# A change to a kernel

A Trainium2 kernel in raw Bass. Each change is traced through the code before it is run; then its result is given, and at the end why.

## The inputs

From the reference program:

~~~python
kernel_name = 'mk_dlrm_tower_d1_rec_r8_269da2'
~~~

The reference program's inputs, by name, type and shape:

~~~text
dense_ctx: float32 [512, 16]
ids: int32 [512, 39]
tbl_0: float32 [12500, 16]
tbl_1: float32 [125000, 16]
tbl_2: float32 [125000, 16]
tbl_3: float32 [125000, 16]
tbl_4: float32 [1250, 16]
tbl_5: float32 [12500, 16]
tbl_6: float32 [12500, 16]
tbl_7: float32 [12500, 16]
tbl_8: float32 [1250, 16]
tbl_9: float32 [125000, 16]
tbl_10: float32 [1000, 16]
tbl_11: float32 [1250, 16]
tbl_12: float32 [1250, 16]
tbl_13: float32 [12500, 16]
tbl_14: float32 [12500, 16]
tbl_15: float32 [1250, 16]
tbl_16: float32 [12500, 16]
tbl_17: float32 [1000, 16]
tbl_18: float32 [1000, 16]
tbl_19: float32 [125000, 16]
tbl_20: float32 [1250, 16]
tbl_21: float32 [12500, 16]
tbl_22: float32 [12500, 16]
tbl_23: float32 [12500, 16]
tbl_24: float32 [1250, 16]
tbl_25: float32 [12500, 16]
tbl_26: float32 [1000, 16]
tbl_27: float32 [1000, 16]
tbl_28: float32 [1000, 16]
tbl_29: float32 [12500, 16]
tbl_30: float32 [1000, 16]
tbl_31: float32 [1250, 16]
tbl_32: float32 [1250, 16]
tbl_33: float32 [125000, 16]
tbl_34: float32 [1000, 16]
tbl_35: float32 [1000, 16]
tbl_36: float32 [1250, 16]
tbl_37: float32 [125000, 16]
tbl_38: float32 [1250, 16]
W_top1: float32 [400, 512]
b_top1: float32 [512]
W_top2: float32 [512, 256]
b_top2: float32 [256]
W_top3: float32 [256, 1]
L0_rec_f0: float32 [1521, 128]
L0_rec_f1: float32 [4992, 128]
L0_rec_f2: float32 [4992, 128]
~~~

## The kernel

This version passes the check below. Parts that the changes do not touch are left out, as marked.

~~~python
from contextlib import ExitStack
import concourse.bass as bass
from concourse import mybir
F32 = mybir.dt.float32
F32R = mybir.dt.float32r
I32 = mybir.dt.int32
ALU = mybir.AluOpType
ACT = mybir.ActivationFunctionType
AX_X = mybir.AxisListType.X
P = 128
NF = 39
D = 16
M = 128
NB = 512
NCHUNK = NB // P
GROUPS = 4
TILES = 4
BT = P // D
BG = BT * TILES
COLS = BG * D
TPC = GROUPS * TILES
# ... lines 22 to 33 stand in the diff
NBANK = len(KIND)
SLOTS = TILES * NBANK
WIDTH = [min(FB, NF - FB * j) for j in range(NBANK)]
YB = 4
STT = sum(w for w, k in zip(WIDTH, KIND) if k == "D")
MUL = sum(w for w, k in zip(WIDTH, KIND) if k == "A")
NA = KIND.count("A")
ADDS = NA
# ... lines 42 to 52 stand in the diff
GRAM = 9
L3_SLOT, L3_STEP = 12, 7
KEEP_Z2_SLOT = 10
Z3_SLOT = 17
# ... lines 57 to 63 left out
N1, N2 = H1 // P, H2 // P
ND = 16
def stt_count(tile, j):
    return tile * STT + sum(w for w, k in zip(WIDTH[:j + 1], KIND) if k == "D")
# ... lines 68 to 74 stand in the diff
        def sb(name, shape, dt=F32):
            return ctx.enter_context(nc.sbuf_tensor(name, shape, dt))
        def psum(name, shape):
            return ctx.enter_context(nc.psum_tensor(name, shape, F32))
        def sem(name):
            return ctx.enter_context(nc.semaphore(name))
# ... lines 81 to 96 stand in the diff
        c_hi = sb("c_hi", [P, 2, COLS], F32R)
        c_lo = sb("c_lo", [P, 2, COLS], F32R)
        scaled = sb("scaled", [P, 2, NA, FB * M])
        flat = scaled[:].rearrange("p u a m -> p (u a m)")
        wab = flat[:, 0:2 * ZB * M].rearrange("p (o k m) -> p o k m", o=2, m=M)
        ws = flat[:, 2 * ZB * M:3 * ZB * M].rearrange("p (k m) -> p k m", m=M)
        psumg = sb("psumg", [P, 2, FB * M])
        part = sb("part", [P, 2, 4, M])
        half = sb("half", [P, 2, 2, M])
        cur2 = sb("cur2", [P, 2, M])
        cur2_hi = sb("cur2_hi", [P, 2, M], F32R)
        cur2_lo = sb("cur2_lo", [P, 2, M], F32R)
        xd = sb("xd", [P, 2, HALF, BT, 2, NF + 1], F32R)
# ... lines 110 to 121 left out
        dn = sb("dn", [P, NCHUNK, ND])
# ... lines 123 to 126 left out
        y_ps = psum("y_ps", [P, YB, FB * M])
        t_ps = psum("t_ps", [P, 2, COLS])
        c_ps = psum("c_ps", [P, COLS])
        m_ps = psum("m_ps", [P, COLS])
# ... lines 131 to 133 left out
        w1_in = sem("w1_in")
        w2_in = sem("w2_in")
        top_in = sem("top_in")
# ... lines 137 to 143 stand in the diff
        w1_high = sem("w1_high")
        w1_low = sem("w1_low")
        turned = sem("turned")
# ... lines 147 to 155 stand in the diff
        c_high = sem("c_high")
        c_low = sem("c_low")
        z1_sum = sem("z1_sum")
# ... lines 159 to 167 left out
        x_low = sem("x_low")
        xd_zero = sem("xd_zero")
        xd_ready = [sem("xd_first"), sem("xd_second")]
# ... lines 171 to 176 left out
        def wait(eng, s, n):
            if not isinstance(n, int) or n > 0:
                eng.wait_ge(s, n)
        def turn1_count(chunk, piece):
            early_group = 0 if isinstance(chunk, int) and chunk == 0 else 1
# ... lines 182 to 203 stand in the diff
                        yield (wab[row:row + n, 0:orders, kb, :],
                               bass.AP(tensor=f0.tensor, offset=f0.offset + first * M,
                                       ap=[[(NF + 1) * M, n], [(second - first) * M if k else M, orders],
                                           [1, M]]))
                        lo += n
# ... lines 209 to 211 left out
        def _(sp):
            def spread(c, h):
                q, t = divmod(h * HALF, TILES)
                if isinstance(c, int) and c == 0 and h < 2:
                    sp.wait_ge(x_low, 1)
                wait(sp, gram_ready, c * TPC + HALF * (h - 1))
                for b in range(BT):
                    rows = slice(b * D, (b + 1) * D)
                    sp.dma_start(xd[rows, h % 2, :, b, :, :].bitcast(F32),
                                 xhl[rows, q, t:t + HALF, :, :].bitcast(F32)).then_inc(xd_ready[h % 2], 16)
            sp.dma_start(ids_sb[:], ids[0:P]).then_inc(ids_in, 16)
            sp.dma_start(ident[:], identity).then_inc(ident_in, 16)
            sp.dma_start(gs[:, 0:NF, :],
                         f1.rearrange("(f g) m -> g f m", g=P)).then_inc(w1_in, 16)
            sp.dma_start(dn[:], dense_ctx.rearrange("(c p) n -> p c n", p=P)).then_inc(dense_in, 16)
            sp.wait_ge(pairs_zero, 1)
            for to, of in pair_list:
                sp.dma_start(to, of).then_inc(pairs_in, 16)
            sp.dma_start(w2[:], f2.rearrange("(f g) m -> g f m", g=P)).then_inc(w2_in, 16)
            sp.dma_start(wt1[:], w_top1[0:3 * M, :].rearrange("(k p) n -> p k n", p=P)).then_inc(top_in, 16)
            sp.dma_start(wt1d[:], w_top1[3 * M:3 * M + ND, :]).then_inc(top_in, 16)
            sp.dma_start(wt2[:], w_top2.rearrange("(k p) n -> p k n", p=P)).then_inc(top_in, 16)
# ... lines 234 to 246 stand in the diff
            def gather(feats):
                for f in feats:
                    nc.gpsimd.indirect_dma_start(
                        xg[:, f, :], None, tables[f],
# ... lines 251 to 265 stand in the diff
                        tile = c * TPC + q * TILES + t
                        u = t % 2
                        n = q * TILES + t
                        counts = FIRST_GATHERS if first else GATHERS
                        feats = () if last else range(sum(counts[:n]), sum(counts[:n + 1]))
                        behind = [feats[len(feats) * i // ADDS:len(feats) * (i + 1) // ADDS]
                                  for i in range(ADDS)] if n else [()] * (ADDS - 1) + [feats]
                        for a in range(1, NA):
                            pool.wait_ge(mul_done, tile * MUL + FB * (a + 1))
                            wait(pool, add_done, tile * ADDS + a - 1)
                            prev = scaled[:, u, 0, :] if a == 1 else psumg[:, (a - 1) % 2, :]
                            nc.gpsimd.tensor_tensor(psumg[:, a % 2, :], prev, scaled[:, u, a, :],
                                                    ALU.add).then_inc(add_done, 1)
                            gather(behind[a - 1])
                        pool.wait_ge(add_done, tile * ADDS + ADDS - 1)
                        wait(pool, cur2_ready, tile - 1)
                        if q == 0 and t == 0 and not last:
                            pool.wait_ge(ids_in, 16 * (c + 2))
                            pool.wait_ge(turned, turn1_count(c, 3))
                        g = psumg[:, (NA - 1) % 2, :].rearrange("p (h m) -> p h m", m=2 * M)
                        nc.gpsimd.tensor_tensor(
                            part[:, u, 2:4, :].rearrange("p h m -> p (h m)"),
                            g[:, 0, :], g[:, 1, :], ALU.add).then_inc(add_done, 1)
                        gather(behind[-1])
            chunk(0, first=True)
            with pool.Fori(1, NCHUNK - 1) as c:
                chunk(c)
            chunk(NCHUNK - 1, last=True)
        @block.scalar
        def _(act):
            def turned_dense():
                act.wait_ge(turned, 1)
# ... lines 298 to 329 stand in the diff
            def cur2_high_out(tile, u):
                act.wait_ge(cur2_ready, tile + 1)
                wait(act, gram_ready, tile - 1)
                nc.scalar.copy(cur2_hi[:, u, :], cur2[:, u, :]).then_inc(cur2_high, 1)
            def keep_z1(c):
                act.wait_ge(z1_sum, GROUPS * (c + 1))
                nc.scalar.copy(z1m[:], z1[:]).then_inc(z1_kept, 1)
            def gram_read(tile, b0):
                act.wait_ge(gram_ready, tile + 1)
                nc.scalar.copy(gs[:, :, b0:b0 + BT],
                               m_ps[:, 0:BT * (NF + 1)].rearrange("p (b f) -> p f b", f=NF + 1)
                               ).then_inc(gram_out, 1)
            def keep_z2(c):
                act.wait_ge(gram_out, TPC * (c + 1))
                nc.scalar.copy(z2m[:], gs[:, NF, :]).then_inc(z2_kept, 1)
            def z3_out(c):
                act.wait_ge(tail_ready, 4 * c + 1)
                nc.scalar.copy(z3m[:], m_ps[:, 0:P]).then_inc(tail_out, 1)
            def h1_out(c, of=m_ps[:]):
                act.wait_ge(tail_ready, 4 * c + 2)
                for n in range(N1):
                    last = nc.scalar.activation(h1s[:, n, :], of[:, n * P:(n + 1) * P], ACT.Relu,
                                                bias=b1[:, n:n + 1])
                last.then_inc(tail_out, 1)
            def h2_out(c):
                act.wait_ge(tail_ready, 4 * c + 3)
                for n in range(N2):
                    last = nc.scalar.activation(h2s[:, n, :], m_ps[:, n * P:(n + 1) * P], ACT.Relu,
                                                bias=b2[:, n:n + 1])
                last.then_inc(tail_out, 1)
            def y_read(c):
                act.wait_ge(tail_ready, 4 * c + 4)
                nc.scalar.copy(ysb[:, bass.ds(c * P, P)], m_ps[0:1, 0:P]).then_inc(tail_out, 1)
            def send(c):
                act.wait_ge(tail_out, 4 * c + 4)
                act.dma_start(out_rows[:, bass.ds(c * P, P)], ysb[:, bass.ds(c * P, P)]).then_inc(y_out, 16)
            def load_ids(c):
                act.dma_start(ids_sb[:], ids[bass.ds(c * P, P)]).then_inc(ids_in, 16)
            def multiply(tile, q, t, j):
                a = KIND[:j].count("A")
                act.wait_ge(y_ready, tile * NBANK + j + 1)
                wait(act, add_done, (tile - 2) * ADDS + max(a, 1))
                for i in range(FB):
                    f = FB * j + i
                    nc.scalar.activation(
                        scaled[:, t % 2, a, i * M:(i + 1) * M],
                        y_ps[:, (t * NBANK + j) % YB, i * M:(i + 1) * M], ACT.Copy,
                        scale=xs[:, q, t, f:f + 1]).then_inc(mul_done, 1)
            turned_dense()
# ... lines 379 to 398 stand in the diff
                    for s in range(SLOTS):
                        t, j = divmod(s, NBANK)
                        tile = c * TPC + q * TILES + t
                        if q == 0 and s == 0 and not last:
                            load_ids(c + 1)
                        if q == GROUPS - 1 and s == KEEP_Z1_SLOT:
                            keep_z1(c)
                        if KIND[j] == "A":
                            multiply(tile, q, t, j)
                        if j == 0 and not (first and q == 0 and t < 2):
# ... lines 409 to 426 stand in the diff
                            cur2_high_out(tile - 1, (t + 1) % 2)
                        if not first:
                            if q == 0 and s == KEEP_Z2_SLOT:
                                keep_z2(c - 1)
                            if q == 0 and s == Z3_SLOT:
                                z3_out(c - 1)
                            if q == 0 and s == H1_SLOT:
                                h1_out(c - 1)
                            if q == 0 and s == H2_SLOT:
                                h2_out(c - 1)
                            if q == 1 and s == Y_SLOT:
                                y_read(c - 1)
                                send(c - 1)
            chunk(0, first=True)
            with act.Fori(1, NCHUNK - 1) as c:
                chunk(c)
            c = NCHUNK - 1
            chunk(c, last=True)
            gram_read(NCHUNK * TPC - 2, P - 2 * BT)
            cur2_high_out(NCHUNK * TPC - 1, 1)
            gram_read(NCHUNK * TPC - 1, P - BT)
            keep_z2(c)
            z3_out(c)
            h1_out(c, t_ps[:, 0, :])
            h2_out(c)
            y_read(c)
# ... lines 453 to 478 stand in the diff
                nc.vector.tensor_tensor(c_lo[:, u, :], c_ps[:], c_hi[:, u, :].bitcast(F32),
                                        ALU.subtract).then_inc(c_low, 1)
            def z1_out(g, q, kept):
                dve.wait_ge(l1_step, (g + 1) * ZB)
                wait(dve, z1_kept, kept)
                nc.vector.tensor_reduce(z1[:, q * BG:(q + 1) * BG],
                                        c_ps[:].rearrange("m (b d) -> m b d", d=D), AX_X,
                                        ALU.add).then_inc(z1_sum, 1)
            def accumulate(tile, q, t, j):
                dve.wait_ge(y_ready, tile * NBANK + j + 1)
                done = stt_count(0, j) - WIDTH[j]
                for i in range(WIDTH[j]):
                    n = done + i
                    f = FB * j + i
                    y = y_ps[:, (t * NBANK + j) % YB, i * M:(i + 1) * M]
                    to = part[:, t % 2, n % 2, :]
                    x = xs[:, q, t, f:f + 1]
                    if n < 2:
                        wait(dve, half_done, tile - 1)
                        nc.vector.tensor_scalar(to, y, x, None, ALU.mult).then_inc(stt_done, 1)
                    else:
                        dve.wait_ge(stt_done, tile * STT + n - 1)
                        nc.vector.scalar_tensor_tensor(out=to, in0=y, scalar=x, in1=to, op0=ALU.mult,
                                                       op1=ALU.add).then_inc(stt_done, 1)
            def finish(tile, u):
                dve.wait_ge(stt_done, (tile + 1) * STT)
                dve.wait_ge(add_done, (tile + 1) * ADDS)
                nc.vector.tensor_tensor(half[:, u, :, :], part[:, u, 0:2, :], part[:, u, 2:4, :],
                                        ALU.add).then_inc(half_done, 1)
                dve.wait_ge(half_done, tile + 1)
                wait(dve, gram_ready, tile - 1)
                nc.vector.tensor_tensor(cur2[:, u, :], half[:, u, 0, :], half[:, u, 1, :],
                                        ALU.add).then_inc(cur2_ready, 1)
            def cur2_low_out(tile, u):
                dve.wait_ge(cur2_high, tile + 1)
                nc.vector.tensor_tensor(cur2_lo[:, u, :], cur2[:, u, :], cur2_hi[:, u, :].bitcast(F32),
                                        ALU.subtract).then_inc(cur2_low, 1)
            nc.vector.memset(xd[:].bitcast(F32), 0.0).then_inc(xd_zero, 1)
# ... lines 517 to 556 stand in the diff
                            z1_out(c * GROUPS + q, q, c)
                        if j == FINISH and not (first and q == 0 and t == 0):
                            finish(tile - 1, (t + 1) % 2)
                        if j == FINISH_LOW and not (first and q == 0 and t == 0):
                            cur2_low_out(tile - 1, (t + 1) % 2)
            chunk(0, first=True)
            with dve.Fori(1, NCHUNK - 1) as c:
                chunk(c)
            chunk(NCHUNK - 1, last=True)
            finish(NCHUNK * TPC - 1, 1)
# ... lines 567 to 592 stand in the diff
                    last = nc.tensor.transpose(to[:, i * P:(i + 1) * P], xg[:, :, d], ident[:])
                last.then_inc(turned, 1)
            def turn_early():
                pe.wait_ge(gathered, 16 * NF)
                for d in range(D):
                    last = nc.tensor.transpose(t_ps[0:NF, 1, d * BG:(d + 1) * BG], xg[0:BG, :, d],
                                               ident[0:BG, 0:BG])
                last.then_inc(early, 1)
                pe.wait_ge(turned_out, 1)
                pe.wait_ge(early_out, 1)
                turn2(0, 0, early)
# ... lines 604 to 641 stand in the diff
                    pe.wait_ge(c_high, g)
                    pe.wait_ge(c_low, g)
                pj, pt = j - YB, tile
                if pj < 0:
                    pj, pt = pj + NBANK, tile - 1
                if isinstance(tile, int) and tile == 0 and j < YB:
                    pe.wait_ge(turned_out, turn1_count(0, j))
                elif KIND[pj] == "D":
                    wait(pe, stt_done, stt_count(pt, pj))
                else:
                    wait(pe, mul_done, mul_count(pt, pj))
                n = WIDTH[j] * M
                w = slice(FB * j * M, FB * j * M + n)
                to = y_ps[:, (t * NBANK + j) % YB, 0:n]
                hi = c_hi[:, u, t * P:(t + 1) * P]
                lo = c_lo[:, u, t * P:(t + 1) * P]
                nc.tensor.matmul(to, hi, w1_hi[:, w], start=True, stop=False)
                nc.tensor.matmul(to, hi, w1_lo[:, w], start=False, stop=False)
                others()
                nc.tensor.matmul(to, lo, w1_hi[:, w], start=False, stop=True).then_inc(y_ready, 1)
            def gram(tile, groups, n, tails):
                wait(pe, gram_out, tile)
                if tails is not None:
                    pe.wait_ge(tail_out, tails)
                pe.wait_ge(xd_ready[n // HALF % 2], 16 * BT * groups)
                pe.wait_ge(cur2_high, tile + 1)
                to = m_ps[:, 0:BT * (NF + 1)].rearrange("p (b f) -> p b f", f=NF + 1)
                u = n % 2
                x_hi, x_lo = (xd[:, n // HALF % 2, n % HALF, :, i, :] for i in range(2))
# ... lines 671 to 675 left out
            def layer3(c, lo, hi):
                if lo == 0:
                    pe.wait_ge(gram_out, TPC * (c + 1))
                for f in range(lo, min(hi, NF)):
                    last = nc.tensor.matmul(m_ps[:, 0:P], w2[:, f, :], gs[:, f, :], start=(f == 0),
                                            stop=(f == NF - 1))
                if hi >= NF:
                    last.then_inc(tail_ready, 1)
            def tower1(c, grams, n):
# ... lines 685 to 689 left out
                to = m_ps[:, n * P:(n + 1) * P]
# ... lines 691 to 695 left out
                last = nc.tensor.matmul(to, wt1d[:, w], dnt[:, d], start=False, stop=(n == N1 - 1),
                                        skip_group_check=True)
                if n == N1 - 1:
                    last.then_inc(tail_ready, 1)
            def last_tower1(c, parts, first=False, done=False):
                to = t_ps[:, 0, :].rearrange("m (n b) -> m n b", b=P)
                for n in range(N1):
                    w = slice(n * P, (n + 1) * P)
                    for weights, z in parts:
                        last = nc.tensor.matmul(to[:, n, :], weights[:, w], z,
                                                start=(first and n == 0 and z is parts[0][1]),
                                                stop=(done and n == N1 - 1), skip_group_check=True)
                if done:
                    last.then_inc(tail_ready, 1)
            def tower2(c, grams, n):
# ... lines 711 to 713 left out
                for k in range(N1):
                    last = nc.tensor.matmul(m_ps[:, n * P:(n + 1) * P], wt2[:, k, n * P:(n + 1) * P],
                                            h1s[:, k, :], start=(n == 0 and k == 0),
                                            stop=(n == N2 - 1 and k == N1 - 1), skip_group_check=True)
                if n == N2 - 1:
                    last.then_inc(tail_ready, 1)
            def tower3(c, grams):
                pe.wait_ge(gram_out, grams)
                pe.wait_ge(tail_out, 4 * c + 3)
                for k in range(N2):
                    last = nc.tensor.matmul(m_ps[0:1, 0:P], wt3[:, k:k + 1], h2s[:, k, :],
                                            start=(k == 0), stop=(k == N2 - 1))
                last.then_inc(tail_ready, 1)
# ... lines 727 to 747 stand in the diff
                    for s in range(SLOTS):
                        t, j = divmod(s, NBANK)
# ... lines 750 to 784 stand in the diff
                            between = not first and 1 <= q * TILES + t <= 4
                            n = q * TILES + t - 1
                            gram(tile - 1, c * GROUPS + n // TILES + 1, n % TPC,
                                 4 * (c - 1) + n + 1 if between else None)
                        if not first:
# ... lines 790 to 797 left out
            chunk(0, first=True)
            with pe.Fori(1, NCHUNK - 1) as c:
                chunk(c)
            c = NCHUNK - 1
# ... lines 802 to 808 stand in the diff
            pe.wait_ge(z2_kept, NCHUNK)
            last_tower1(c, ((wt1[:, 1, :], z2m[:]),))
            pe.wait_ge(tail_out, 4 * c + 1)
# ... lines 812 to 840 left out
~~~

## The check

Each version is built for the chip and then run in the instruction-level simulator with its race detector on. The run must end, and the outputs must be finite and agree with the reference within bounds. A version can fail by a data race, a semaphore race, a deadlock, NaN or inf, wrong values, a read of memory that it has not written, or a refusal by the build. The simulator fills memory that was never written with NaN and refuses most reads of bytes that still belong to an earlier tile.

## Change 1, to the kernel above

~~~diff
--- before.py
+++ after.py
@@ -22,12 +22,10 @@
 HALF = TILES // 2
 NK = NF // 2 + 1
 KB = 3
-NPROD = -(-NK // KB)
-START = 3
-PAIRS = NK * NF
-ZB = -(-PAIRS // P)
-REST = PAIRS - P * (ZB - 1)
-R_HH, R_LH, R_HL = 0, 32, 64
+ZB = -(-NK // KB)
+ROWS = KB * NF
+RING = 4
+BLOCKS = GROUPS * ZB
 XW = NF + NK - 1
 FB = 4
 KIND = "ADADADADAD"
@@ -42,11 +40,11 @@
 STEP = 3
 TURN2_SLOT = 1
 LAST_TURN2_SLOT = 5
-PRODUCT_SLOT = 5
-TRANSPOSE_SLOT = PRODUCT_SLOT + STEP + 4
-LOW_LAG = 1
+PRODUCT_SLOT = 9
+HIGH_LAG = 1
+LOW_LAG = 2
 L1_LAG = 5
-C_SLOT = TRANSPOSE_SLOT + STEP * (ZB - 1) + L1_LAG
+C_SLOT = PRODUCT_SLOT + STEP * (ZB - 1) + L1_LAG
 Z1_SLOT = 1
 FINISH = 4
 FINISH_LOW = 5
@@ -68,7 +66,7 @@
 def mul_count(tile, j):
     return tile * MUL + sum(w for w, k in zip(WIDTH[:j + 1], KIND) if k == "A")
 def krows(k):
-    return min(P, PAIRS - P * k)
+    return min(KB, NK - KB * k) * NF
 def build(nc, dense_ctx, ids, tables, w_top1, b_top1, w_top2, b_top2, w_top3, f0, f1, f2,
           identity, out):
     with ExitStack() as ctx:
@@ -81,16 +79,16 @@
         ident = sb("ident", [P, P])
         ids_sb = sb("ids_sb", [P, NF], I32)
         xg = sb("xg", [P, NF, D])
-        xt = sb("xt", [NF, P * D])
-        xs = sb("xs", [P, GROUPS, TILES, XW])
+        xt = sb("xt", [XW, P * D])
+        xs = sb("xs", [P, GROUPS, TILES, NF])
         xhl = sb("xhl", [P, GROUPS, TILES, 2, NF + 1], F32R)
-        zp = sb("zp", [P, TILES, PAIRS])
-        z_hi = sb("z_hi", [P, 3, COLS], F32R)
-        z_lo = sb("z_lo", [P, 3, COLS], F32R)
-        z_rest = sb("z_rest", [P, COLS], F32R)
-        wr = sb("wr", [P, M], F32R)
-        ws_hi = sb("ws_hi", [P, ZB - 1, M], F32R)
-        ws_lo = sb("ws_lo", [P, ZB - 1, M], F32R)
+        one_side = sb("one_side", [ROWS, 2, COLS])
+        other_side = sb("other_side", [ROWS, RING, COLS])
+        zp = sb("zp", [ROWS, 2, COLS])
+        z_hi = sb("z_hi", [ROWS, 3, COLS], F32R)
+        z_lo = sb("z_lo", [ROWS, 3, COLS], F32R)
+        ws_hi = sb("ws_hi", [P, ZB, M], F32R)
+        ws_lo = sb("ws_lo", [P, ZB, M], F32R)
         w1_hi = sb("w1_hi", [P, NF * M], F32R)
         w1_lo = sb("w1_lo", [P, NF * M], F32R)
         w2 = sb("w2", [P, NF, M])
@@ -137,7 +135,7 @@
         dense_in = sem("dense_in")
         ids_in = sem("ids_in")
         gathered = sem("gathered")
-        zeros_set = sem("zeros_set")
+        ones_set = sem("ones_set")
         ws_sum = sem("ws_sum")
         ws_high = sem("ws_high")
         ws_low = sem("ws_low")
@@ -147,9 +145,10 @@
         turned_out = sem("turned_out")
         early = sem("early")
         early_out = sem("early_out")
-        early_products = sem("early_products")
+        again_in = sem("again_in")
+        one_in = [sem(f"one_in{i}") for i in range(2)]
+        other_in = [sem(f"other_in{i}") for i in range(RING)]
         multiplied = sem("multiplied")
-        z_turned = sem("z_turned")
         z_high = sem("z_high")
         z_low = sem("z_low")
         l1_step = sem("l1_step")
@@ -182,22 +181,22 @@
             return chunk * 8 + 1 + piece + 1 - early_group
         def turn2_count(chunk, q):
             return chunk * 8 + 5 + q
-        def product_count(g, n):
-            return (g - 1) * NPROD + START + n
-        def product_views(q, k):
-            nk = min(KB, NK - KB * k)
-            w = xs[:, q, :, KB * k:KB * k + nk + NF - 1]
-            ahead = bass.AP(tensor=w.tensor, offset=w.offset, ap=[w.ap[0], w.ap[1], [1, nk], [1, NF]])
-            of = xs[:, q, :, 0:NF].unsqueeze(2).to_broadcast([P, TILES, nk, NF])
-            to = zp[:, :, KB * NF * k:KB * NF * k + nk * NF].rearrange("p t (k f) -> p t k f", f=NF)
-            return to, of, ahead
+        def turn1_bank(piece):
+            return (1 + piece) % 2
+        def turn2_bank(q):
+            return (5 + q) % 2
+        def loads(k):
+            return min(KB, NK - KB * k)
+        def other_count(chunk, i):
+            one_chunk = sum(loads(n % ZB) for n in range(i % RING, BLOCKS, RING))
+            return 16 * (chunk * one_chunk + sum(loads(n % ZB) for n in range(i % RING, i + 1, RING)))
         out_rows = out.rearrange("b o -> o b")
         def pair_loads():
             for k in range(NK):
                 for lo, hi in ((0, NF - k), (NF - k, NF)):
                     while lo < hi:
-                        kb, row = divmod(k * NF + lo, P)
-                        n = min(hi - lo, P - row)
+                        kb, row = k // KB, k % KB * NF + lo
+                        n = hi - lo
                         g = (lo + k) % NF
                         first, second = sorted((lo * NF + g, g * NF + lo))
                         orders = 2 if k else 1
@@ -234,13 +233,51 @@
             sp.dma_start(wt3[:], w_top3).then_inc(top_in, 16)
             sp.dma_start(b1[:], b_top1).then_inc(top_in, 16)
             sp.dma_start(b2[:], b_top2).then_inc(top_in, 16)
+            def again(c, columns=slice(0, P * D)):
+                if columns.stop == COLS:
+                    sp.wait_ge(early_out, 1)
+                else:
+                    sp.wait_ge(turned_out, turn1_count(c, 3))
+                sp.dma_start(xt[NF:XW, columns], xt[0:XW - NF, columns]).then_inc(again_in, 16)
+            def lay_out(c, q, k, agains=None):
+                i = q * ZB + k
+                columns = slice(q * COLS, (q + 1) * COLS)
+                if agains is not None:
+                    sp.wait_ge(again_in, 16 * agains)
+                if k == 0:
+                    for n in range(KB):
+                        sp.dma_start(one_side[n * NF:(n + 1) * NF, q % 2, :],
+                                     xt[0:NF, columns]).then_inc(one_in[q % 2], 16)
+                wait(sp, multiplied, c * BLOCKS + i + 1 - RING)
+                for n in range(loads(k)):
+                    first = KB * k + n
+                    sp.dma_start(other_side[n * NF:(n + 1) * NF, i % RING, :],
+                                 xt[first:first + NF, columns]).then_inc(other_in[i % RING], 16)
+            again(0, slice(0, COLS))
+            for k in range(ZB):
+                lay_out(0, 0, k, 1 if k == 0 else None)
+            again(0, slice(COLS, P * D))
+            for k in range(RING):
+                lay_out(0, 1, k, 2 if k == 0 else None)
             sp.wait_ge(xd_zero, 1)
-            def chunk(c):
-                for h in range(GROUPS * TILES // HALF):
-                    spread(c, h)
+            def chunk(c, last=False):
+                for q in range(GROUPS):
+                    spread(c, 2 * q)
+                    spread(c, 2 * q + 1)
+                    if q < 3 or not last:
+                        to = (c, q + 1) if q < 3 else (c + 1, 0)
+                        for k in range(RING, ZB):
+                            lay_out(*to, k)
+                    if q < 2 or not last:
+                        to = (c, q + 2) if q < 2 else (c + 1, q - 2)
+                        if q == 2:
+                            again(c + 1)
+                        for k in range(RING):
+                            lay_out(*to, k, c + 3 if q == 2 and k == 0 else None)
             chunk(0)
-            with sp.Fori(1, NCHUNK) as c:
+            with sp.Fori(1, NCHUNK - 1) as c:
                 chunk(c)
+            chunk(NCHUNK - 1, last=True)
             sp.wait_ge(y_out, 16 * NCHUNK)
         @block.gpsimd
         def _(pool):
@@ -251,15 +288,9 @@
                         bass.IndirectOffsetOnAxis(ap=ids_sb[:, f:f + 1], axis=0)).then_inc(gathered, 16)
             nc.gpsimd.memset(wab[:, 1, :, :], 0.0).then_inc(pairs_zero, 1)
             nc.gpsimd.memset(xhl[:, :, :, 0, NF:].bitcast(F32), 1.0)
-            nc.gpsimd.memset(xhl[:, :, :, 1, NF:].bitcast(F32), 0.0)
-            nc.gpsimd.memset(z_rest[:].bitcast(F32), 0.0)
-            nc.gpsimd.memset(wr[:].bitcast(F32), 0.0).then_inc(zeros_set, 1)
+            nc.gpsimd.memset(xhl[:, :, :, 1, NF:].bitcast(F32), 0.0).then_inc(ones_set, 1)
             pool.wait_ge(ids_in, 16)
             gather(range(NF))
-            pool.wait_ge(early_out, 2)
-            for k in range(START, NPROD):
-                to, of, ahead = product_views(0, k)
-                nc.gpsimd.tensor_tensor(to, of, ahead, ALU.mult).then_inc(early_products, 1)
             def chunk(c, first=False, last=False):
                 for q in range(GROUPS):
                     for t in range(TILES):
@@ -298,32 +329,29 @@
                 nc.scalar.copy(dnt[:], t_ps[0:ND, 0, :]).then_inc(turned_out, 1)
             def turn1_out(chunk, piece, of):
                 act.wait_ge(turned, turn1_count(chunk, piece))
-                to = xt[:].rearrange("f (b d) -> f d b", d=D)[:, 4 * piece:4 * piece + 4, :]
-                nc.scalar.copy(to, of.rearrange("f (d b) -> f d b", b=P)).then_inc(turned_out, 1)
+                start = BG if isinstance(chunk, int) and chunk == 0 else 0
+                to = xt[0:NF, :].rearrange("f (b d) -> f d b", d=D)[:, 4 * piece:4 * piece + 4, start:]
+                nc.scalar.copy(to, of.rearrange("f (d b) -> f d b", b=P)[:, :, start:]
+                               ).then_inc(turned_out, 1)
             def group_out(q, bank):
                 of = t_ps[:, bank, 0:TILES * NF].rearrange("p (t f) -> p t f", f=NF)
                 nc.scalar.copy(xs[:, q, :, 0:NF], of)
-                nc.scalar.copy(xs[:, q, :, NF:XW], of[:, :, 0:XW - NF])
                 return nc.scalar.copy(xhl[:, q, :, 0, 0:NF], of)
             def turn2_out(chunk, q, bank):
                 act.wait_ge(turned, turn2_count(chunk, q))
                 group_out(q, bank).then_inc(turned_out, 1)
             def early_group_out():
                 act.wait_ge(early, 1)
-                nc.scalar.copy(xt[:, 0:COLS].rearrange("f (b d) -> f d b", d=D),
+                nc.scalar.copy(xt[0:NF, 0:COLS].rearrange("f (b d) -> f d b", d=D),
                                t_ps[0:NF, 1, :].rearrange("f (d b) -> f d b", b=BG)
                                ).then_inc(early_out, 1)
                 act.wait_ge(early, 2)
                 group_out(0, 0).then_inc(early_out, 1)
-            def z_high_out(g, k, bank):
-                act.wait_ge(z_turned, g * ZB + k + 1)
-                wait(act, l1_step, g * ZB + k - 2 if 3 <= k < ZB - 1 else g * ZB)
-                of = t_ps[0:krows(k), bank, :]
-                if k < ZB - 1:
-                    nc.scalar.copy(z_hi[:, k % 3, :], of).then_inc(z_high, 1)
-                else:
-                    nc.scalar.copy(z_rest[R_LH:R_LH + REST, :], of)
-                    nc.scalar.copy(z_rest[R_HH:R_HH + REST, :], of).then_inc(z_high, 1)
+            def z_high_out(g, k, i):
+                act.wait_ge(multiplied, g * ZB + k + 1)
+                wait(act, l1_step, g * ZB + k - 2 if k >= 3 else g * ZB)
+                r = krows(k)
+                nc.scalar.copy(z_hi[0:r, k % 3, :], zp[0:r, i % 2, :]).then_inc(z_high, 1)
             def c_high_out(g, u):
                 act.wait_ge(l1_step, (g + 1) * ZB)
                 nc.scalar.copy(c_hi[:, u, :], c_ps[:]).then_inc(c_high, 1)
@@ -379,20 +407,17 @@
             act.wait_ge(w1_in, 16)
             nc.scalar.copy(w1_hi[:], w1).then_inc(w1_high, 1)
             act.wait_ge(ws_sum, 1)
-            act.wait_ge(zeros_set, 1)
-            nc.scalar.copy(ws_hi[:], ws[:, 0:ZB - 1, :])
-            for row in (R_HH, R_HL):
-                last = nc.scalar.copy(wr[row:row + REST, :], ws[0:REST, ZB - 1, :])
-            last.then_inc(ws_high, 1)
+            r = krows(ZB - 1)
+            nc.scalar.copy(ws_hi[0:ROWS, 0:ZB - 1, :], ws[0:ROWS, 0:ZB - 1, :])
+            nc.scalar.copy(ws_hi[0:r, ZB - 1, :], ws[0:r, ZB - 1, :]).then_inc(ws_high, 1)
             early_group_out()
-            for k in range(ZB):
-                z_high_out(0, k, k % 2)
-            c_high_out(0, 0)
             for piece in range(4):
                 turn1_out(0, piece, y_ps[0:NF, piece, :])
+            for k in range(ZB):
+                z_high_out(0, k, k)
+            c_high_out(0, 0)
             act.wait_ge(top_in, 96)
             def chunk(c, first=False, last=False):
-                bank = 1
                 for q in range(GROUPS):
                     prep = not (last and q == GROUPS - 1)
                     g1 = c * GROUPS + q + 1
@@ -409,18 +434,14 @@
                             gram_read(tile - 2, (q * BG + (t - 2) * BT) % P)
                         if prep:
                             if q < 3 and s == TURN2_SLOT:
-                                turn2_out(c, q + 1, bank % 2)
-                                bank += 1
+                                turn2_out(c, q + 1, turn2_bank(q + 1))
                             if q == 3 and s < 4:
-                                turn1_out(c + 1, s, t_ps[0:NF, bank % 2, :])
-                                bank += 1
+                                turn1_out(c + 1, s, t_ps[0:NF, turn1_bank(s), :])
                             if q == 3 and s == LAST_TURN2_SLOT:
-                                turn2_out(c + 1, 0, bank % 2)
-                                bank += 1
-                            k, r = divmod(s - TRANSPOSE_SLOT, STEP)
+                                turn2_out(c + 1, 0, turn2_bank(0))
+                            k, r = divmod(s - PRODUCT_SLOT - HIGH_LAG, STEP)
                             if r == 0 and 0 <= k < ZB:
-                                z_high_out(g1, k, bank % 2)
-                                bank += 1
+                                z_high_out(g1, k, (q + 1) * ZB + k)
                             if s == C_SLOT:
                                 c_high_out(g1, (q + 1) % 2)
                         if j == FINISH and not (first and q == 0 and t == 0):
@@ -453,26 +474,28 @@
             send(c)
         @block.vector
         def _(dve):
-            def products(g, k, q):
+            def embeddings_low(c, q, early=False):
+                if early:
+                    dve.wait_ge(early_out, 2)
+                else:
+                    dve.wait_ge(turned_out, turn2_count(c, q))
+                nc.vector.tensor_tensor(xhl[:, q, :, 1, 0:NF], xs[:, q, :, :],
+                                        xhl[:, q, :, 0, 0:NF].bitcast(F32),
+                                        ALU.subtract).then_inc(x_low, 1)
+            def products(c, q, k):
+                i = q * ZB + k
+                r = krows(k)
                 if k == 0:
-                    if isinstance(g, int) and g == 0:
-                        dve.wait_ge(early_out, 2)
-                    else:
-                        dve.wait_ge(turned_out, turn2_count(*q))
-                    wait(dve, z_turned, g * ZB)
-                to, of, ahead = product_views(q[1], k)
-                nc.vector.tensor_tensor(to, of, ahead, ALU.mult).then_inc(multiplied, 1)
-                if k == 0:
-                    nc.vector.tensor_tensor(xhl[:, q[1], :, 1, 0:NF], xs[:, q[1], :, 0:NF],
-                                            xhl[:, q[1], :, 0, 0:NF].bitcast(F32),
-                                            ALU.subtract).then_inc(x_low, 1)
-            def z_low_out(g, k, bank):
+                    dve.wait_ge(one_in[q % 2], 16 * KB * (c * (GROUPS // 2) + q // 2 + 1))
+                dve.wait_ge(other_in[i % RING], other_count(c, i))
+                wait(dve, z_low, c * BLOCKS + i - 1)
+                nc.vector.tensor_tensor(zp[0:r, i % 2, :], one_side[0:r, q % 2, :],
+                                        other_side[0:r, i % RING, :], ALU.mult).then_inc(multiplied, 1)
+            def z_low_out(g, k, i):
                 dve.wait_ge(z_high, g * ZB + k + 1)
                 r = krows(k)
-                high, low = z_hi[:, k % 3, :], z_lo[:, k % 3, :]
-                if k == ZB - 1:
-                    high, low = z_rest[R_HH:R_HH + REST, :], z_rest[R_HL:R_HL + REST, :]
-                nc.vector.tensor_tensor(low, t_ps[0:r, bank, :], high.bitcast(F32),
+                nc.vector.tensor_tensor(z_lo[0:r, k % 3, :], zp[0:r, i % 2, :],
+                                        z_hi[0:r, k % 3, :].bitcast(F32),
                                         ALU.subtract).then_inc(z_low, 1)
             def c_low_out(g, u):
                 dve.wait_ge(c_high, g + 1)
@@ -517,40 +540,42 @@
             dve.wait_ge(w1_high, 1)
             nc.vector.tensor_tensor(w1_lo[:], w1, w1_hi[:].bitcast(F32), ALU.subtract).then_inc(w1_low, 1)
             dve.wait_ge(pairs_in, 16 * len(pair_list))
-            nc.vector.tensor_tensor(ws[:, 0:ZB - 1, :], wab[:, 0, 0:ZB - 1, :], wab[:, 1, 0:ZB - 1, :],
-                                    ALU.add)
-            nc.vector.tensor_tensor(ws[0:REST, ZB - 1, :], wab[0:REST, 0, ZB - 1, :],
-                                    wab[0:REST, 1, ZB - 1, :], ALU.add).then_inc(ws_sum, 1)
+            r = krows(ZB - 1)
+            nc.vector.tensor_tensor(ws[0:ROWS, 0:ZB - 1, :], wab[0:ROWS, 0, 0:ZB - 1, :],
+                                    wab[0:ROWS, 1, 0:ZB - 1, :], ALU.add)
+            nc.vector.tensor_tensor(ws[0:r, ZB - 1, :], wab[0:r, 0, ZB - 1, :], wab[0:r, 1, ZB - 1, :],
+                                    ALU.add).then_inc(ws_sum, 1)
             dve.wait_ge(ws_high, 1)
-            nc.vector.tensor_tensor(ws_lo[:], ws[:, 0:ZB - 1, :], ws_hi[:].bitcast(F32), ALU.subtract)
-            nc.vector.tensor_tensor(wr[R_LH:R_LH + REST, :], ws[0:REST, ZB - 1, :],
-                                    wr[R_HH:R_HH + REST, :].bitcast(F32), ALU.subtract).then_inc(ws_low, 1)
-            for k in range(START):
-                products(0, k, (0, 0))
+            nc.vector.tensor_tensor(ws_lo[0:ROWS, 0:ZB - 1, :], ws[0:ROWS, 0:ZB - 1, :],
+                                    ws_hi[0:ROWS, 0:ZB - 1, :].bitcast(F32), ALU.subtract)
+            nc.vector.tensor_tensor(ws_lo[0:r, ZB - 1, :], ws[0:r, ZB - 1, :],
+                                    ws_hi[0:r, ZB - 1, :].bitcast(F32), ALU.subtract).then_inc(ws_low, 1)
+            embeddings_low(0, 0, early=True)
+            products(0, 0, 0)
             for k in range(ZB):
-                z_low_out(0, k, k % 2)
+                if k + 1 < ZB:
+                    products(0, 0, k + 1)
+                z_low_out(0, k, k)
             c_low_out(0, 0)
             def chunk(c, first=False, last=False):
-                bank = 1
                 for q in range(GROUPS):
                     prep = not (last and q == GROUPS - 1)
                     g1 = c * GROUPS + q + 1
                     nxt = (c, q + 1) if q < 3 else (c + 1, 0)
-                    if prep:
-                        bank += 5 if q == 3 else 1
                     for s in range(SLOTS):
                         t, j = divmod(s, NBANK)
                         tile = c * TPC + q * TILES + t
                         if KIND[j] == "D":
                             accumulate(tile, q, t, j)
                         if prep:
+                            if s == PRODUCT_SLOT - 1:
+                                embeddings_low(*nxt)
                             k, r = divmod(s - PRODUCT_SLOT, STEP)
-                            if r == 0 and 0 <= k < NPROD:
-                                products(g1, k, nxt)
-                            k, r = divmod(s - TRANSPOSE_SLOT - LOW_LAG, STEP)
                             if r == 0 and 0 <= k < ZB:
-                                z_low_out(g1, k, bank % 2)
-                                bank += 1
+                                products(*nxt, k)
+                            k, r = divmod(s - PRODUCT_SLOT - LOW_LAG, STEP)
+                            if r == 0 and 0 <= k < ZB:
+                                z_low_out(g1, k, (q + 1) * ZB + k)
                             if s == C_SLOT + 1:
                                 c_low_out(g1, (q + 1) % 2)
                         if s == Z1_SLOT:
@@ -567,26 +592,21 @@
             cur2_low_out(NCHUNK * TPC - 1, 1)
         @block.tensor
         def _(pe):
-            def bank_free(g, k):
-                if k < 0:
-                    g, k = g - 1, k + ZB
-                wait(pe, z_low, g * ZB + k + 1)
             def turn_dense():
                 pe.wait_ge(dense_in, 16)
                 pe.wait_ge(ident_in, 16)
                 for c in range(NCHUNK):
                     last = nc.tensor.transpose(t_ps[0:ND, 0, c * P:(c + 1) * P], dn[:, c, :], ident[:])
                 last.then_inc(turned, 1)
-            def turn1_waits(chunk, piece, g):
+            def turn1_waits(chunk, piece):
                 if piece == 0:
                     pe.wait_ge(gathered, 16 * NF * (chunk + 1))
-                if piece < 2:
-                    bank_free(g, piece - 2)
+                pe.wait_ge(turned_out, turn1_count(chunk, piece) - 2)
+            def turn2_waits(chunk, q):
+                if q < 2:
+                    pe.wait_ge(turned_out, turn1_count(chunk, 3))
                 else:
-                    pe.wait_ge(turned_out, turn1_count(chunk, piece - 2))
-            def turn2_waits(chunk, q, g):
-                pe.wait_ge(turned_out, turn1_count(chunk, 3))
-                bank_free(g, -2)
+                    pe.wait_ge(turned_out, turn2_count(chunk, q) - 2)
             def turn1(piece, to):
                 for i in range(4):
                     d = 4 * piece + i
@@ -604,38 +624,21 @@
             def turn2(q, bank, done=turned):
                 for t in range(TILES):
                     a = (q * TILES + t) * P
-                    last = nc.tensor.transpose(t_ps[:, bank, t * NF:(t + 1) * NF], xt[:, a:a + P],
+                    last = nc.tensor.transpose(t_ps[:, bank, t * NF:(t + 1) * NF], xt[0:NF, a:a + P],
                                                ident[0:NF, 0:NF])
                 last.then_inc(done, 1)
-            def z_turn(g, k, bank, after):
-                n = min(k + 2, NPROD)
-                if isinstance(g, int) and g == 0:
-                    pe.wait_ge(multiplied, min(n, START))
-                    wait(pe, early_products, n - START)
-                else:
-                    pe.wait_ge(multiplied, product_count(g, n))
-                after()
-                r = krows(k)
-                for t in range(TILES):
-                    last = nc.tensor.transpose(t_ps[0:r, bank, t * P:(t + 1) * P], zp[:, t, P * k:P * k + r],
-                                               ident[:])
-                last.then_inc(z_turned, 1)
             def layer1(g, k):
                 if k == 0:
                     wait(pe, z1_sum, g)
                     wait(pe, c_low, g)
                 pe.wait_ge(z_high, g * ZB + k + 1)
-                if k == ZB - 1:
-                    pe.wait_ge(z_low, g * ZB + k + 1)
-                    n = R_HL + REST
-                    nc.tensor.matmul(c_ps[:], wr[0:n, :], z_rest[0:n, :], start=False,
-                                     stop=True).then_inc(l1_step, 1)
-                    return
-                nc.tensor.matmul(c_ps[:], ws_hi[:, k, :], z_hi[:, k % 3, :], start=(k == 0), stop=False)
-                nc.tensor.matmul(c_ps[:], ws_lo[:, k, :], z_hi[:, k % 3, :], start=False, stop=False)
+                r = krows(k)
+                hi, lo = z_hi[0:r, k % 3, :], z_lo[0:r, k % 3, :]
+                nc.tensor.matmul(c_ps[:], ws_hi[0:r, k, :], hi, start=(k == 0), stop=False)
+                nc.tensor.matmul(c_ps[:], ws_lo[0:r, k, :], hi, start=False, stop=False)
                 pe.wait_ge(z_low, g * ZB + k + 1)
-                nc.tensor.matmul(c_ps[:], ws_hi[:, k, :], z_lo[:, k % 3, :], start=False,
-                                 stop=False).then_inc(l1_step, 1)
+                nc.tensor.matmul(c_ps[:], ws_hi[0:r, k, :], lo, start=False,
+                                 stop=(k == ZB - 1)).then_inc(l1_step, 1)
             def layer2(tile, q, t, j, g, others=lambda: None):
                 u = q % 2
                 if t == 0 and j == 0:
@@ -727,21 +730,14 @@
             turn_dense()
             turn_early()
             pe.wait_ge(ws_low, 1)
+            for piece in range(4):
+                turn1(piece, y_ps[0:NF, piece, :])
             for k in range(ZB):
-                z_turn(0, k, k % 2, (lambda: pe.wait_ge(early_out, 2)) if k < 2 else
-                       (lambda: bank_free(0, k - 2)))
-                if k:
-                    layer1(0, k - 1)
-            turn1(0, y_ps[0:NF, 0, :])
-            turn1(1, y_ps[0:NF, 1, :])
-            layer1(0, ZB - 1)
-            turn1(2, y_ps[0:NF, 2, :])
-            turn1(3, y_ps[0:NF, 3, :])
+                layer1(0, k)
             pe.wait_ge(w1_low, 1)
             pe.wait_ge(top_in, 96)
             pe.wait_ge(w2_in, 16)
             def chunk(c, first=False, last=False):
-                bank = 1
                 for q in range(GROUPS):
                     prep = not (last and q == GROUPS - 1)
                     g1 = c * GROUPS + q + 1
@@ -750,35 +746,20 @@
                         tile = c * TPC + q * TILES + t
                         def others():
                             if prep and q < 3 and s == TURN2_SLOT:
-                                turn2_waits(c, q + 1, g1)
+                                turn2_waits(c, q + 1)
                             if prep and q == 3 and s < 4:
-                                turn1_waits(c + 1, s, g1)
+                                turn1_waits(c + 1, s)
                             if prep and q == 3 and s == LAST_TURN2_SLOT:
-                                turn2_waits(c + 1, 0, g1)
+                                turn2_waits(c + 1, 0)
                         layer2(tile, q, t, j, g1, others)
                         if prep:
                             if q < 3 and s == TURN2_SLOT:
-                                turn2(q + 1, bank % 2)
-                                bank += 1
+                                turn2(q + 1, turn2_bank(q + 1))
                             if q == 3 and s < 4:
-                                turn1(s, t_ps[0:NF, bank % 2, :])
-                                bank += 1
+                                turn1(s, t_ps[0:NF, turn1_bank(s), :])
                             if q == 3 and s == LAST_TURN2_SLOT:
-                                turn2(0, bank % 2)
-                                bank += 1
-                            k, r = divmod(s - TRANSPOSE_SLOT, STEP)
-                            if r == 0 and 0 <= k < ZB:
-                                def after():
-                                    if k >= 2:
-                                        bank_free(g1, k - 2)
-                                    elif q == 3:
-                                        pe.wait_ge(turned_out, turn2_count(c + 1, 0))
-                                    else:
-                                        pe.wait_ge(turned_out, turn2_count(c, q + 1))
-                                        bank_free(g1, -1)
-                                z_turn(g1, k, bank % 2, after)
-                                bank += 1
-                            k, r = divmod(s - TRANSPOSE_SLOT - L1_LAG, STEP)
+                                turn2(0, turn2_bank(0))
+                            k, r = divmod(s - PRODUCT_SLOT - L1_LAG, STEP)
                             if r == 0 and 0 <= k < ZB:
                                 layer1(g1, k)
                         if j == GRAM and not (first and q == 0 and t == 0):
@@ -802,7 +783,7 @@
             chunk(c, last=True)
             n = NCHUNK * TPC
             pe.wait_ge(z1_kept, NCHUNK)
-            bank_free(NCHUNK * GROUPS - 1, ZB - 1)
+            pe.wait_ge(turned_out, turn2_count(c, GROUPS - 1))
             last_tower1(c, ((wt1[:, 0, :], z1m[:]), (wt1d[:], dnt[:, c * P:])), first=True)
             gram(n - 1, n // TILES, TPC - 1, None)
             layer3(c, 0, NF)
~~~

### Trace

1. Hunks in order.
- Constants: the product blocks become 7 blocks of KB*NF = 117 rows (ZB = 7, RING = 4, BLOCKS = 28). Slots move to PRODUCT_SLOT = 9, HIGH_LAG = 1, LOW_LAG = 2, C_SLOT = 9+18+5 = 32.
- `krows`: 117, or 78 for k = 6.
- Buffers: `xt` gets 58 rows, `xs` shrinks to NF, `one_side` and `other_side` are new, `zp` becomes [117,2,512], `z_rest` and `wr` go.
- Semaphores: `zeros_set` becomes `ones_set`; `again_in`, `one_in`, `other_in` are new; `early_products` and `z_turned` go.
- Helpers: bank functions for `t_ps`, `loads`, `other_count`, pair rows.
- SP: `again` and `lay_out` DMAs.
- Pool: memsets of `z_rest` and `wr` and the early products are removed.
- ACT: `turn1_out`, `group_out`, `z_high_out`; the `zeros_set` wait goes.
- DVE: `embeddings_low`, `products`, `z_low_out`.
- PE: `z_turn` and `bank_free` go; `layer1` contracts r rows.

2. Shapes. `xt[first:first+NF]` reaches 19+39 = 58 = XW. Pair rows `k % KB * NF + lo` end at 117, or 78 for k = 18, 19, matching `ws[0:r, ZB-1]`. Every compute operand starts at partition 0, so the DVE inputs share a quadrant. Matmul operands both have r rows, and the output is 512 fp32, one bank. Legal as printed.

3. Space. Added: 4096 + 8192 + 4096 for the three product buffers and 1024 for `ws_hi`/`ws_lo`, 17408 bytes. Removed: 12480 (old `zp`) + 2048 + 512 + 1216 (`xs`) = 16256. Growth is 1152 bytes per partition. Several allocations are left out, so no total can be formed.

4. Is `one_side` overwritten early? `lay_out` issues it before its `multiplied` wait. But group q+2's block 0 follows SP's wait for group q+1's block 6, `multiplied >= c*28 + (q+1)*7 + 3`. All of group q ends at (q+1)*7, so its reads are finished. The `one_in` counts 48, 96, ... likewise never overlap between generations.

5. The ring. Block i waits `multiplied >= c*28+i-3`, so block i-4 has been read. `other_count`: 4 and 7 are coprime, so each slot sees every block kind once per chunk, 6*3+2 = 20 loads. For i = 4 at chunk 0, slot 0 holds blocks 0 and 4: 16*(3+3) = 96, six DMAs. The earlier generation was consumed before the new one is issued, so the wait has one meaning.

6. `xt` lifetime. In chunk 0 `turn1_out` skips the first BG samples, hence columns below 512, which the first `again` and `lay_out` read meanwhile. For c+1, ACT writes `xt` at group 3 slot 0. At group 2 slot 28 ACT waited for `multiplied` of block 27, which followed DVE's `other_in` and `one_in` waits. Those DMA reads have landed. `again(c+1)` waits `turn1_count(c+1, 3)`, which is after that point too. `again_in` goes 16, 32, then 16*(c+3), each waited before the next is issued.

7. `zp`, `z_hi`, `z_lo`. Product i waits `z_low >= c*28+i-1`, so block i-2 has been split; `z_low` itself waited `z_high`, so ACT has read it too. In ACT and DVE, i = (q+1)*7+k at q = 3 gives 28+k, the same parity as k. `z_hi[k % 3]` is rewritten after `l1_step >= g*7+k-2`, i.e. block k-3 multiplied; for k < 3 the whole previous group is finished.

8. `t_ps` banks. Sequence: turn2(1..3) use 0, 1, 0; turn1 pieces use 1, 0, 1, 0; the next turn2(0) uses 1. They alternate, and each waits for its own count minus 2 or more: chunk 1 piece 0 has count 9 and waits 7, which is turn2(0, 2). `last_tower1` takes bank 0 after turn2(c, 3), also bank 0, was read.

9. Deadlock. Start: the first `again` needs `early_out` 1, which needs `ws_sum` and the pair loads issued earlier by SP. PE puts turn1 before layer1, and ACT puts `turn1_out` before `z_high_out`, so they agree. DVE issues product k+1 before `z_low_out(k)`, waiting `z_low >= k`, available. Middle: at q = 2 SP stalls until group 3 slot 3; spread(c, 6), needed at slot 19, comes after that. Block 4 at slot 21 needs spread(c, 7)'s gram at slot 9. No cycle is seen. The gather counts are left out.

10. `xs` read by ACT's scale. The old product chain carried it; now `z_low_out` follows `embeddings_low`, which waited `turned_out`, and ACT waits `l1_step` before the next group. That still connects.

11. Removed waits. `act.wait_ge(zeros_set, 1)` is gone. What now waits for `ones_set`? The diff has its creation and `nc.gpsimd.memset(xhl[:, :, :, 1, NF:]...).then_inc(ones_set, 1)`, and nothing else. Unchanged left-out lines cannot use a new name. The two memsets fill column NF of `xhl` with 1 and 0.

12. First reader of those bytes: `spread(0, 0)` copies `xhl[rows, q, t:t+HALF, :, :]`, all 40 columns. Its waits are `x_low >= 1` and `xd_zero`; the gram wait is negative and skipped. `x_low` comes from DVE after `early_out` 2, from ACT after `early`, from PE after `gathered`. `gathered` is raised by indirect DMAs, issued by Pool after the memsets.

13. Does that chain cover the memsets? It covers the gathers, not the memsets. The Trainium skill's GPSIMD page says completion of a Pool instruction gates whatever waits on its semaphore and does not hold back the next Pool instruction. No Pool instruction waits for the memset before the gather; `pool.wait_ge(ids_in, 16)` concerns a load. The gather's completion therefore does not prove the memset complete. The kernel itself waits on `tail_out` before `act.dma_start` in `send`.

14. Later spreads (h >= 2) depend on `gram_ready`, `cur2_ready` and `add_done` from later Pool adds, so only spread(0, 0) and spread(0, 1) are exposed. In time the memsets finish microseconds earlier, so values should be right; the fault would be one of ordering.

15. Weighing: the counts, rings, banks and queues close. What stays open is Pool's write of `xhl` column NF against SP's first DMA reads, with `ones_set` raised and never awaited. A detector that credits Pool's program order through the gather would let the version pass; one that goes by completion would report a data race. The second is held somewhat likelier.

Verdict before the run: it fails with a data race (chance of passing: 46 in 100).

### Result

The version failed with a data race.

~~~text
RaceCondition: Single-core race (core 0)
READ(xhl) without proper synchronization with prior op WRITE(xhl) which is Pool instruction #6, but this READ is only synchronized with Pool instructions through #5. The current op is SDMA packets on HWDGE queue of SP (qSPDynamicHW) engines 0,1,2,3,4,5,6,7,8,9,10,11,12,13,14,15 (#90 on engine 0).
Prior Instruction I-783 :  PL Memset out=[dt.float32@xhl_set+39:[[1280, 128], [80, 16]]] mode=Const constant=1065353216 
Current Instruction I-156 :  SP DMACopy wait:S[x_low]>=1 out=[dt.float32@xd_set:[[2560, 16], [640, 2], [1, 80]]] in=[dt.float32@xhl_set:[[1280, 16], [80, 2], [1, 80]]] queue=qSPDynamicHW mode=Copy oob_is_err=True cce_op=AluOpType.bypass single_packet=False ant_dge_precooked=False  update:S[xd_first]+=16
~~~

## Trying a fix

Steps 11 to 13 found it. WRITE(xhl), Pool #6, is the 1.0 memset of column 39 (`NF`); the READ is `spread(0, 0)`, ordered only through Pool #5 by `x_low`. The repair is an SP wait on `ones_set`, raised by the later 0.0 memset, before the first spread; it covers both columns.

~~~diff
--- before.py
+++ after.py
@@ -261,4 +261,5 @@
                 lay_out(0, 1, k, 2 if k == 0 else None)
             sp.wait_ge(xd_zero, 1)
+            sp.wait_ge(ones_set, 1)
             def chunk(c, last=False):
                 for q in range(GROUPS):
~~~

The wait orders every spread after both `xhl` memsets, since the increment hangs on the later Pool one; the old kernel relied on the same rule for `z_rest` through `zeros_set`. Pool reaches these memsets with no prior printed wait, so no deadlock follows, and no space is added. The remaining risk is a second fault in the new DMA rings or in left-out lines that this early race hid; the traced counts close, so passing is likely. Chance of passing: 82 in 100.

The patched version passed the check.

The run confirms that the message's pair was this version's fault for this check; the patched version was not run on a chip. The order through Pool #5 does not rest on `x_low` alone, as the try puts it: #5 is the `wab` memset just before the pair's write, and SP itself waits for its `pairs_zero` earlier; `x_low` reaches no later Pool compute instruction. The patch cures the fault: SP now waits for the completion of Pool's second `xhl` memset before any `spread`. It gives up no part of the change and holds back only what SP issues from there on. By the printed code, ACT could wait on `ones_set` instead, where `act.wait_ge(zeros_set, 1)` stood; that was not run.

## Why change 1 failed

The deciding rule is on the Trainium skill's GPSIMD page: completion gates what waits on the instruction's semaphore, and it does not hold back the next Pool instruction.

In the passing kernel ACT waited for `zeros_set`, raised by the last memset, before `ws_high` and `early_group_out()`. That order reached `x_low` and so SP.

On a chip the gathers and transposes between leave the memsets long to finish. Harm is unclear and not run.

The trace in hindsight. The forecast before the first run was right, and steps 11 to 13 decided it. Recounts agree: 17408 against 16256 bytes, 20 loads per ring slot, `multiplied` at (q+1)*7+3, slots 19, 21 and 28. The result settles the doubt of step 15: the checker does not credit Pool's program order through the gathers. That the values would be right (step 14) is a guess about time, not run. Step 9 left the gather counts to lines not printed and step 3 formed no total; the patched version passes with both unchanged, so neither fails this check.

To carry over. When a change deletes a wait along with the buffers it was named for, list every other write that its semaphore covered, here the constant column of `xhl`, and find on the way to the first reader a wait or an explicit drain that still covers it, the wait on the new semaphore or on that of a later Pool compute instruction. A DMA that the same Pool queue issues later, with no wait on Pool for that work and no explicit drain between, does not show the checker that an earlier Pool memset has completed.
